# Perceiver block: cross-attention, selective state-space scan, routed mixture of experts

A Trainium2 kernel in raw Bass, and a series of changes to it. Each change is traced through the code, then its result is given.

The kernel handles four groups of four sequences: each group goes through cross-attention over a context, then projections and a convolution, then a selective scan of `NS` = 16 state steps, and the experts follow at the end. SyncE issues the DMAs, TensorE fills the PSUM banks, ScalarE and VectorE evacuate them, ScalarE computes the decays into the two slots of `dA`, and VectorE runs the scan steps, the norms and the routing. For all but the last group, the scan steps of group `g` are spread over the attention and projections of group `g + 1`, with `LEAD` placing steps before the eight attention units and `TAIL` after them. The rows for each step pass through `bc_dram` into the two slots of `bcs`. Counting semaphores order everything: `bc_in` and `da_rdy` feed a step, `scan_rd` and `step_done` release its slots, and `a_full`/`a_free` and `d_full`/`d_free` hand PSUM banks back and forth.

## The inputs

The reference program's inputs, by name, type and shape:

~~~text
x: float32 [16, 64, 512]
ctx_1024: float32 [16, 512, 512]
L0_xattn_Wq: float32 [512, 512]
L0_xattn_bq: float32 [512]
L0_xattn_Wk: float32 [512, 512]
L0_xattn_bk: float32 [512]
L0_xattn_Wv: float32 [512, 512]
L0_xattn_bv: float32 [512]
L0_attn_x_proj_w: float32 [1024, 512]
L0_attn_dt_proj_w: float32 [1024, 512]
L0_attn_dt_proj_b: float32 [1024]
L0_attn_A_log: float32 [1024, 16]
L0_attn_D: float32 [1024]
L0_attn_B_proj_w: float32 [16, 512]
L0_attn_C_proj_w: float32 [16, 512]
L0_attn_conv_w: float32 [1024, 1, 4]
L0_attn_conv_b: float32 [1024]
L0_attn_out_proj_w: float32 [512, 1024]
L0_ffn_gate_weight: float32 [16, 512]
L0_ffn_e_bias: float32 [16]
L0_ffn_gate_proj: float32 [16, 256, 512]
L0_ffn_up_proj: float32 [16, 256, 512]
L0_ffn_down_proj: float32 [16, 512, 256]
~~~

## The kernel

This version passes the check below. Parts that the changes do not touch are left out, as marked.

~~~python
from contextlib import ExitStack
import concourse.bass as bass
from concourse import mybir
ALU = mybir.AluOpType
ACT = mybir.ActivationFunctionType
F32 = mybir.dt.float32
F32R = mybir.dt.float32r
AX_X = mybir.AxisListType.X
P = 128
D = 512
DC = D // P
T = 64
NB = 16
S_CTX = 512
KEYS = S_CTX // 2
KC = KEYS // P
G = 4
GB = NB // G
GT = GB * T
NT = GT // P
NU = 2 * GB
TI = T // 2
H = 8
DH = D // H
Q = H * TI
QB = Q // P
DI = 1024
NBK = DI // P
NS = 16
SW = NBK * GT
TAPS = 4
E = 16
TOPK = 4
I = 256
IC = I // P
NG = 4
PIECES = 2
RAW = 5
CA = G - 1
JA = E * CA
JOBS = JA + E
SCAN_FROM = 4
SCAN_JOBS = 39
OUT_JOB = SCAN_FROM + SCAN_JOBS + 1
BK_PER_NORM = 512 // (NT * P)
EPS = 1e-5
RESET = 1e30
C_BQ = 0
C_BV = C_BQ + DC
C_DTB = C_BV + DC
C_CW = C_DTB + NBK
C_CB = C_CW + NBK * TAPS
C_D = C_CB + NBK
C_A = C_D + NBK
C_BK = C_A + NBK * NS
C_EB = C_BK + DC * H
C_T4 = C_EB + E
C_T16 = C_T4 + NG * NG
C_ID = C_T16 + E * E
C_END = C_ID + P
def job(j):
    return (j // CA, j // CA, j % CA) if j < JA else (E + j - JA, j - JA, G - 1)
def first_job(c):
    return c if c < CA else JA
def x_item(j):
    return j + 2 * min(j + 1, CA) + (2 if j >= JA else 0)
def y_item(j):
    return j + (1 if j >= OUT_JOB else 0)
def last_job(k):
    return CA * (k + 1) - 1 if k < E else JA + k - E
# ... lines 71 to 77 left out
SCAN_PARTS = 4
STATS_UNIT = 3
def scan_parts(j):
    return [(q // SCAN_PARTS, q % SCAN_PARTS) for q in range(SCAN_PARTS, NS * SCAN_PARTS)
            if SCAN_FROM + (q - SCAN_PARTS) * SCAN_JOBS // ((NS - 1) * SCAN_PARTS) == j]
def perceiver_block(nc, x, ctx_t, ctx_n, wq_t, wk, wv_t, xp_t, dt_t, bc_t, ow_t, gate_t,
                    eg_t, eu_t, ed_t, params, bc_dram, out):
    with ExitStack() as es:
        def sb(name, cols, dtype=F32, stack=es):
            return stack.enter_context(nc.sbuf_tensor(name, [P, cols], dtype))
        def sem(name):
            return es.enter_context(nc.semaphore(name))
# ... lines 90 to 93 left out
        sb8 = nrm_[0:H, 0:NU * Q].rearrange("p (u h i) -> p u h i", u=NU, h=H)
        bcT = nrm_[0:2 * NS, 0:GT]
        comb_ = sb("comb", G * NT * E)
        xT_ = sb("normed_t", DC * GT)
# ... lines 98 to 124 left out
        with ExitStack() as early:
# ... lines 126 to 137 left out
            XP = GB * (T + TAPS - 1)
            xi_ = sb("conv_in", 2 * 2 * XP, stack=early)
            xi = [xi_[:, s * 2 * XP:(s + 1) * 2 * XP].rearrange("p (k t) -> p k t", t=T + TAPS - 1) for s in range(2)]
            bcw_ = sb("bc_weights", DC * 2 * NS, stack=early)
            bcw = bcw_[:, :].rearrange("p (c n) -> p c n", c=DC)
            QT_ = sb("queries_ctx", NU * DC * Q, stack=early)
            QT = QT_[:, :].rearrange("p (u c q) -> p u c q", u=NU, c=DC)
            dtw = QT_[:, 0:4096].rearrange("p (c n) -> p c n", c=DC)
            xp = QT_[:, 4096:8192].rearrange("p (c n) -> p c n", c=DC)
            sp_tmp = QT_[:, 0:SW]
            th_tmp = QT_[:, SW:2 * SW]
        del_s = [del_0[:, :], del_1[:, :]]
# ... lines 150 to 152 left out
        def gate_up_slot(s):
            return [[sb(f"w_{n}{p}_{s}", 1024, F32R)[:, :].rearrange("p (c i) -> p c i", c=DC) for p in range(PIECES)]
                    for n in ("hi", "lo")]
        def input_slot(s):
            return [sb(f"x_{n}_{s}", DC * GT, F32R)[:, :] for n in ("hi", "lo")]
        def down_slot(s):
            return sb(f"w_down_{s}", IC * D)[:, :].rearrange("p (i d) -> p i d", i=IC)
# ... lines 160 to 169 left out
        bank = [es.enter_context(nc.psum_tensor(f"bank{i}", [P, 512], F32)) for i in range(8)]
        X = [(bank[0], bank[1]), (bank[2], bank[3])]
        Y = [(bank[4], bank[5]), (bank[6], bank[7])]
# ... lines 173 to 188 left out
        out_done = sem("out_done")
        act_step = sem("act_step")
        dve_step = sem("dve_step")
        aexp = sem("a_exp")
# ... lines 193 to 202 left out
        q_full = sem("ctx_queries_full")
        q_free = sem("ctx_queries_copied")
        s_full = sem("scores_full")
        nm_rdy = sem("neg_max_ready")
        p_exp = sem("probs_exp")
        sum_rdy = sem("sum_inverted")
        p_nrm = sem("probs_normed")
        t_full = sem("probsT_full")
        t_copied = sem("probsT_copied")
        x1_rdy = sem("attn_added")
        bc_rdy = sem("bc_ready")
        conv_done = sem("conv_done")
        sp_rdy = sem("softplus_ready")
        tanh_rdy = sem("tanh_ready")
        dl_rdy = sem("delta_ready")
        ys_rdy = sem("y_started")
        da_rdy = sem("decay_ready")
        scan_rd = sem("decay_read")
        step_done = sem("scan_step_done")
        w_hi_rdy = sem("w_hi_ready")
        w_rdy = sem("w_split")
        xt_rdy = sem("experts_x_t_ready")
        xm_rdy = sem("experts_x_split")
        lg_rdy = sem("logits_ready")
        x_full = sem("x_pair_full")
        x_free = sem("x_pair_free")
        th_rdy = sem("tanh_gate_ready")
        h_rdy = sem("hidden_ready")
        y_full = sem("y_pair_full")
        y_free = sem("y_pair_free")
        out_rdy = sem("out_ready")
        SOFT = 2
        TAIL = 2
        LEAD = 4
        NORM_A = DC // BK_PER_NORM
        QPAIRS = DC * DC // 2
        ATTN_A = DC + 2 * NU + DC
        PROJ_A = 1 + NBK
        GROUP_A = 2 * NORM_A + ATTN_A + PROJ_A
        CONV_JOBS = [NORM_A + ATTN_A + NORM_A + 1 + NBK // 2 + g * GROUP_A for g in range(G)]
        class Count:
            n = 0
        def ctx_read(n):
            return NORM_A + n // NU * GROUP_A + DC + 2 * (n % NU + 1)
        block = es.enter_context(nc.Block())
        @block.sync
        def _(sp):
            def load_ctx_t(n):
                if n < G * NU:
                    if n >= 2:
                        sp.wait_ge(s_full, n - 1)
                    sp.dma_start(ctxT[n % 2], ctx_t[n // 2, n % 2].rearrange("(c p) k -> p c k", p=P))\
                      .then_inc(ctxT_in[n % 2], 16)
            def load_ctx_n(n):
                if n < G * NU:
                    if n >= 2:
                        sp.wait_ge(a_full, ctx_read(n - 2))
                    rows = ctx_n[n // 2].rearrange("(j p two) d -> two p j d", p=P, two=2)
                    sp.dma_start(ctxN[n % 2], rows[n % 2]).then_inc(ctxN_in[n % 2], 16)
            def load_proj(g):
                sp.wait_ge(x1_rdy, g + 1)
                sp.dma_start(dtw, dt_t.rearrange("(c p) n -> p c n", p=P)).then_inc(dtw_in, 16)
                sp.dma_start(xp, xp_t.rearrange("(c p) n -> p c n", p=P)).then_inc(xpw_in, 16)
            def store_bc(g):
                sp.wait_ge(bc_rdy, g + 1)
                sp.dma_start(bc_dram[g], bcT).then_inc(bc_out, 16)
                sp.wait_ge(bc_out, 16 * (g + 1))
            def load_bc(k):
                if k >= 2:
                    sp.wait_ge(step_done, k - 1)
                src = bc_dram[k // NS].rearrange("(w s) t -> s w t", w=2)[k % NS]
                sp.dma_start(bcs[k % 2], src.unsqueeze(0).to_broadcast([P, 2, GT])).then_inc(bc_in[k % 2], 16)
            def load_raw(q):
# ... lines 276 to 292 left out
            def store_out(first, end, ready):
                sp.wait_ge(out_rdy, ready)
                sp.dma_start(out[first * P:end * P].rearrange("(n p) d -> p n d", p=P), xs[:, first:end, :])\
                  .then_inc(out_done, 16)
            sp.dma_start(par[:, :], params).then_inc(par_in, 16)
            x_v = x.rearrange("(n p) d -> p n d", p=P)
            sp.dma_start(xs[:, 0:NT, :], x_v[:, 0:NT, :]).then_inc(x_in, 16)
            sp.dma_start(wq, wq_t.rearrange("(c p) e -> p c e", p=P)).then_inc(wq_in, 16)
            sp.dma_start(wkt, wk.rearrange("(c p) e -> p c e", p=P)).then_inc(wk_in, 16)
            load_ctx_t(0)
            load_ctx_t(1)
            load_ctx_n(0)
            sp.dma_start(wv, wv_t.rearrange("(c p) e -> p c e", p=P)).then_inc(wv_in, 16)
            sp.dma_start(xs[:, NT:, :], x_v[:, NT:, :]).then_inc(xr_in, 16)
            sp.dma_start(bcw, bc_t.rearrange("(c p) e -> p c e", p=P)).then_inc(sw_in, 16)
            sp.dma_start(gwt, gate_t.rearrange("(c p) e -> p c e", p=P)).then_inc(sw_in, 16)
            sp.dma_start(ow, ow_t.rearrange("(k p) d -> p k d", p=P)).then_inc(ow_in, 16)
            for n in range(1, NU + 1):
                load_ctx_t(n + 1)
                load_ctx_n(n)
            load_proj(0)
            store_bc(0)
            load_bc(0)
            load_bc(1)
            for g in range(G - 1):
                for s in range(LEAD):
                    load_bc(g * NS + s + 2)
                for k in range(NU):
                    n = (g + 1) * NU + k + 1
                    load_ctx_t(n + 1)
                    load_ctx_n(n)
                    load_bc(g * NS + LEAD + k + 2)
                for s in range(LEAD + NU + 2, LEAD + NU + TAIL + 2):
                    load_bc(g * NS + s)
                load_proj(g + 1)
                for s in range(LEAD + NU + TAIL + 2, NS):
                    load_bc(g * NS + s)
                if g + 1 == G - 1:
                    load_raw(0)
                    load_raw(1)
                    load_raw(2)
                    load_down(0)
                store_bc(g + 1)
                load_bc((g + 1) * NS)
                load_bc((g + 1) * NS + 1)
            for q in range(3, RAW + PIECES):
                load_raw(q)
            load_down(1)
            load_bc((G - 1) * NS + 2)
            for j in range(-1, JOBS):
                for k, p in splits(j):
                    load_raw(k * PIECES + p + RAW)
                if j >= 1 and last_job(job(j - 1)[0]) == j - 1:
                    load_down(job(j - 1)[0] + 2)
                for state, part in scan_parts(j):
                    if part == SCAN_PARTS - 1 and state + 2 < NS:
                        load_bc((G - 1) * NS + state + 2)
            store_out(0, CA * NT, 1)
            store_out(CA * NT, G * NT, 2)
            sp.wait_ge(out_done, 32)
        @block.tensor
        def _(pe):
            ja, jd, norms = Count(), Count(), Count()
            def job_a():
                if ja.n >= 2:
                    pe.wait_ge(a_free, ja.n - 1)
                ja.n += 1
                return bank[6 + (ja.n - 1) % 2]
            def job_d():
                if jd.n >= 2:
                    pe.wait_ge(d_free, jd.n - 1)
                jd.n += 1
                return bank[4 + (jd.n - 1) % 2]
# ... lines 366 to 375 left out
            def attn_prep(g):
                if g == 0:
                    pe.wait_ge(wq_in, 16)
                pe.wait_ge(a_free, ja.n)
                for m in range(DC):
                    b = job_a()
                    for c in range(DC):
                        mm = pe.matmul(b[:, 0:GT], wq[:, c, m * P:(m + 1) * P], xT[:, c, :],
                                       start=(c == 0), stop=(c == DC - 1))
                    mm.then_inc(a_full, 1)
                pe.wait_ge(a_free, ja.n)
                b = job_d()
                for m in range(DC):
                    mm = pe.matmul(b[0:H, 0:GT], par[:, C_BK + m * H:C_BK + (m + 1) * H], qT[:, m, :],
                                   start=(m == 0), stop=(m == DC - 1))
                mm.then_inc(d_full, 1)
                if g == 0:
                    pe.wait_ge(wk_in, 16)
                for c in range(DC):
                    for mp in range(DC // 2):
                        n = g * QPAIRS + c * DC // 2 + mp
                        if n >= 2:
                            pe.wait_ge(q_free, n - 1)
                        pair = X[n % 2]
                        for k in range(2):
                            m = 2 * mp + k
                            for hh in range(2):
                                r = slice(hh * DH, (hh + 1) * DH)
                                mm = pe.matmul(pair[hh][:, k * GT:(k + 1) * GT], wkt[r, m, c * P:(c + 1) * P],
                                               qT[r, m, :], start=True, stop=True)
                        mm.then_inc(q_full, 1)
                pe.wait_ge(q_free, (g + 1) * QPAIRS)
                pe.wait_ge(sb8_rdy, g + 1)
# ... lines 409 to 469 left out
            def projections(g):
                if g == 0:
                    pe.wait_ge(sw_in, 32)
                pe.wait_ge(a_free, ja.n)
                b = job_a()
                for c in range(DC):
                    mm = pe.matmul(b[0:2 * NS, 0:GT], bcw[:, c, :], xT[:, c, :], start=(c == 0), stop=(c == DC - 1))
                mm.then_inc(a_full, 1)
                for w, landed in ((dtw, dtw_in), (xp, xpw_in)):
                    pe.wait_ge(landed, 16 * (g + 1))
                    for k in range(0, NBK, 2):
                        b = job_a()
                        for kk in range(2):
                            for c in range(DC):
                                mm = pe.matmul(b[:, kk * GT:(kk + 1) * GT], w[:, c, (k + kk) * P:(k + kk + 1) * P],
                                               xT[:, c, :], start=(c == 0), stop=(c == DC - 1))
                        mm.then_inc(a_full, 1)
            def out_proj(g):
                if g == 0:
                    pe.wait_ge(ow_in, 16)
                pe.wait_ge(step_done, NS * (g + 1))
                for t in range(NT):
                    b = job_d()
# ... lines 493 to 496 left out
            def x_pair(n):
                if n >= 2:
                    pe.wait_ge(x_free, n - 1)
                return X[n % 2]
            def prepare(c):
                n = x_item(first_job(c)) - 2
                b = x_pair(n)
                norms.n += 1
                pe.wait_ge(nrm_rdy, norms.n)
                for k in range(DC):
                    for t in range(NT):
                        o = (k % BK_PER_NORM * NT + t) * P
                        mm = pe.transpose(b[k // BK_PER_NORM][:, o:o + P], nrm[:, (c + 1) % 2 * NT + t, k * P:(k + 1) * P], ident)
                mm.then_inc(x_full, 1)
                b = x_pair(n + 1)
                pe.wait_ge(xt_rdy, c + 1)
                for t in range(NT):
                    for k in range(DC):
                        mm = pe.matmul(b[0][:, t * E:(t + 1) * E], xT[:, k, t * P:(t + 1) * P], gwt[:, k, :],
                                       start=(k == 0), stop=(k == DC - 1))
                mm.then_inc(x_full, 1)
            def split_matmul(o, w, x, chunks):
                terms = [(a, b, k) for a, b in ((0, 0), (0, 1), (1, 0)) for k in range(chunks)]
                for q, (a, b, k) in enumerate(terms):
                    mm = pe.matmul(o, w[a](k), x[b](k), start=(q == 0), stop=(q == len(terms) - 1))
                return mm
            def gate_up(j):
# ... lines 524 to 534 left out
            def y_pair(n):
                if n >= 2:
                    pe.wait_ge(y_free, n - 1)
                return Y[n % 2]
# ... lines 539 to 551 left out
            def last_out_proj():
                b = y_pair(y_item(OUT_JOB) - 1)
                pe.wait_ge(step_done, NS * G)
                for t in range(NT):
                    for k in range(NBK):
# ... lines 557 to 585 left out
        def _(act):
            ja, chain, norms = Count(), Count(), Count()
            def step(ins):
                chain.n += 1
                ins.then_inc(act_step, 1)
                act.wait_ge(act_step, chain.n)
            def job_a():
                ja.n += 1
                act.wait_ge(a_full, ja.n)
                return bank[6 + (ja.n - 1) % 2]
# ... lines 596 to 606 left out
            def attn_prep(g):
                for m in range(DC):
                    b = job_a()
                    o = qT[:, m, :].rearrange("p (b two i) -> p b i two", two=2, i=TI)
                    act.activation(o, b[:, 0:GT].rearrange("p (b i two) -> p b i two", two=2, i=TI), ACT.Identity,
                                   bias=par[:, C_BQ + m:C_BQ + m + 1], scale=DH ** -0.5).then_inc(a_free, 1)
                lead = list(range(2, LEAD + 2)) if g > 0 else []
                if len(lead) > DC:
                    scan_decay(g - 1, lead.pop(0))
                for c in range(DC):
                    q = QT[:, :, c, :].rearrange("p u (mp k hh i) -> p mp hh k u i", mp=2, k=2, hh=2)
                    for mp in range(DC // 2):
                        n = g * QPAIRS + c * DC // 2 + mp
                        act.wait_ge(q_full, n + 1)
                        for hh in range(2):
                            ins = act.activation(q[:, mp, hh], X[n % 2][hh][:, :].rearrange("p (k u i) -> p k u i", k=2, u=NU),
                                                 ACT.Copy)
                        ins.then_inc(q_free, 1)
                    if lead:
                        scan_decay(g - 1, lead.pop(0))
                assert not lead
            def exps(n):
                act.wait_ge(nm_rdy, n + 1)
                if n >= 2:
                    act.wait_ge(t_full, n - 1)
                for qb in range(QB):
                    ins = act.activation(prob[n % 2][:, qb, :], bank[n % 2][:, qb * KEYS:(qb + 1) * KEYS], ACT.Exp,
                                         bias=nmax[:, n % 2 * QB + qb:n % 2 * QB + qb + 1],
                                         accum_out=rsum[:, n % 2 * QB + qb:n % 2 * QB + qb + 1])
                ins.then_inc(p_exp, 1)
            def normalise(n):
                act.wait_ge(sum_rdy, n + 1)
                for qb in range(QB):
                    ins = act.activation(prob[n % 2][:, qb, :], prob[n % 2][:, qb, :], ACT.Copy,
                                         scale=rsum[:, n % 2 * QB + qb:n % 2 * QB + qb + 1])
                ins.then_inc(p_nrm, 1)
            def keep_ctx(k):
# ... lines 644 to 652 left out
                   .then_inc(t_copied, 1)
            def attn_end():
                for m in range(DC):
                    b = job_a()
                    o = qT[:, m, :].rearrange("p (b i two) -> p b i two", two=2, i=TI)
                    act.activation(o, b[:, 0:GT].rearrange("p (b two i) -> p b i two", two=2, i=TI), ACT.Identity,
                                   bias=par[:, C_BV + m:C_BV + m + 1]).then_inc(a_free, 1)
            def proj_bc(g):
                b = job_a()
                act.activation(bcT, b[0:2 * NS, 0:GT], ACT.Copy).then_inc(a_free, 1)
                act.wait_ge(a_free, ja.n)
                act.nop().then_inc(bc_rdy, 1)
            def proj_dt(g, k0):
                b = job_a()
                for k in range(2):
                    ins = act.activation(dlt[g % 2][:, k0 + k, :], b[:, k * GT:(k + 1) * GT], ACT.Identity,
                                         bias=par[:, C_DTB + k0 + k:C_DTB + k0 + k + 1])
                ins.then_inc(a_free, 1)
            def proj_x(g, k0):
                n = g * NBK // 2 + k0 // 2
                b = job_a()
                act.wait_ge(pad_rdy, 1)
                if n >= 2:
                    act.wait_ge(conv_done, n - 1)
                act.activation(xi[n % 2][:, :, TAPS - 1:], b[:, :].rearrange("p (k t) -> p k t", t=T), ACT.Copy)
                for kk in range(2):
                    k = k0 + kk
                    w = C_CW + k * TAPS + TAPS - 1
                    ins = act.activation(u[g % 2][:, k, :], b[:, kk * GT:(kk + 1) * GT], ACT.Identity,
                                         bias=par[:, C_CB + k:C_CB + k + 1], scale=par[:, w:w + 1])
                ins.then_inc(a_free, 1)
            def softplus(g):
                act.wait_ge(a_free, CONV_JOBS[g])
                step(act.activation(sp_tmp, del_s[g % 2], ACT.Abs))
                step(act.activation(sp_tmp, sp_tmp, ACT.Exp, scale=-1.0))
                act.activation(sp_tmp, sp_tmp, ACT.Ln, bias=1.0).then_inc(sp_rdy, 1)
            def silu(g):
                act.wait_ge(conv_done, (g + 1) * NBK // 2)
                act.activation(th_tmp, u_s[g % 2], ACT.Tanh, scale=0.5).then_inc(tanh_rdy, 1)
            def y_start(g):
                act.wait_ge(dl_rdy, g + 1)
                if g > 0:
                    act.wait_ge(d_full, (g + 1) * (1 + NT) + g * NT)
                for k in range(NBK):
                    ins = act.activation(acc[:, k, :], th_tmp[:, k * GT:(k + 1) * GT], ACT.Copy,
                                         scale=par[:, C_D + k:C_D + k + 1])
                ins.then_inc(ys_rdy, 1)
                act.wait_ge(ys_rdy, g + 1)
            def scan_decay(g, j, first=0, end=NBK):
                n = g * NS + j
                if j == 0 and first == 0:
                    act.wait_ge(dl_rdy, g + 1)
                if n >= 2 and first == 0:
                    act.wait_ge(scan_rd, n - 1)
                for k in range(first, end):
                    c = C_A + k * NS + j
                    ins = act.activation(dA[n % 2][:, k * GT:(k + 1) * GT], dlt[g % 2][:, k, :], ACT.Exp,
                                         scale=par[:, c:c + 1])
                if end == NBK:
                    ins.then_inc(da_rdy, 1)
            def attention_units(g):
                for k in range(NU):
                    n = g * NU + k
                    if n == STATS_UNIT:
                        norm_std((G - 1) * NT, mv1_, rstd1, NT)
                    exps(n)
                    if g > 0:
                        scan_decay(g - 1, LEAD + k + 2, 0, NBK // 2)
                    normalise(n)
                    if k >= 1:
                        keep_ctx(k - 1)
                    if g > 0:
                        scan_decay(g - 1, LEAD + k + 2, NBK // 2)
                    copy_probs(n)
                keep_ctx(NU - 1)
# ... lines 728 to 731 left out
                    act.wait_ge(x_full, x_item(last_job(k - 2)) + 1)
                act.activation(w_gu[k % 2][0][p].rearrange("p c i -> p (c i)"), raw[q % RAW], ACT.Copy).then_inc(w_hi_rdy, 1)
            def prepare(c):
                n = x_item(first_job(c)) - 2
                act.wait_ge(x_full, n + 1)
                for k in range(2):
                    ins = act.activation(xT_[:, k * 512:(k + 1) * 512], X[n % 2][k][:, :], ACT.Copy)
                    ins = act.activation(xm[c % CA][0][:, k * 512:(k + 1) * 512], X[n % 2][k][:, :], ACT.Copy)
                ins.then_inc(xt_rdy, 1)
                if c + 1 < CA:
                    norm_std(NT)
                act.wait_ge(x_full, n + 2)
                act.activation(lgs[c], X[(n + 1) % 2][0][:, 0:NT * E], ACT.Exp, scale=-1.0).then_inc(lg_rdy, 1)
            def gate_tanh(j):
                n = x_item(j)
                act.wait_ge(x_full, n + 1)
                if j >= 2:
                    act.wait_ge(y_full, y_item(j - 2) + 1)
                act.activation(hid[j % 2], X[n % 2][0][:, :], ACT.Tanh, scale=0.5).then_inc(th_rdy, 1)
            def projections(g):
                late = list(range(LEAD + NU + TAIL + 1, NS)) if g > 0 else []
                norm_std(NT)
                if g + 1 == G:
                    norm_std(NT)
                norm_copy(xT, NT)
                proj_bc(g)
                for k in range(0, NBK, 2):
                    proj_dt(g, k)
                    if late:
                        scan_decay(g - 1, late.pop(0))
                assert not late
                if SOFT == 0:
                    softplus(g)
                for k in range(0, NBK, 2):
                    proj_x(g, k)
                    if k == 2 * (SOFT - 1):
                        softplus(g)
                if g == G - 1:
                    prepare(0)
                    for p in range(PIECES):
                        split_hi(0, p)
                silu(g)
                if g + 1 < G:
                    norm_copy(xT, NT)
            act.wait_ge(par_in, 16)
            act.activation(par[:, C_A:C_A + NBK * NS], par[:, C_A:C_A + NBK * NS], ACT.Exp).then_inc(aexp, 1)
            act.wait_ge(ones_rdy, 1)
            norm_std(NT, mv1_, rstd1)
            norm_copy(xT, NT)
            attn_prep(0)
            attention_units(0)
            attn_end()
            projections(0)
            for g in range(G - 1):
                scan_decay(g, 0)
                scan_decay(g, 1)
                y_start(g)
                attn_prep(g + 1)
                attention_units(g + 1)
                for s in range(LEAD + NU + 2, LEAD + NU + TAIL + 1):
                    scan_decay(g, s)
                attn_end()
                projections(g + 1)
            scan_decay(G - 1, 0)
            scan_decay(G - 1, 1)
            y_start(G - 1)
            for j in range(-1, JOBS):
                if j >= 0 and j + 1 < JOBS and first_job(job(j + 1)[2]) == j + 1:
                    prepare(job(j + 1)[2])
                if j == -1:
                    gate_tanh(0)
                for k, p in splits(j):
                    split_hi(k, p)
                if 0 < j + 1 < JOBS:
                    gate_tanh(j + 1)
                if j == -1:
                    scan_decay(G - 1, 2)
                if j == OUT_JOB + 1:
                    norm_std(NT)
                for state, part in scan_parts(j):
                    if part == 1 and state + 2 < NS:
                        scan_decay(G - 1, state + 2)
        @block.vector
        def _(dve):
            jd, chain, norms, stats = Count(), Count(), Count(), Count()
            def step(ins):
                chain.n += 1
                ins.then_inc(dve_step, 1)
                dve.wait_ge(dve_step, chain.n)
            def job_d():
                jd.n += 1
                dve.wait_ge(d_full, jd.n)
                return bank[4 + (jd.n - 1) % 2]
# ... lines 825 to 833 left out
            def norm_apply(tile0, slot, var=mv_, std=rstd, first=0):
                for t in range(NT):
                    q = first + t
                    ins = dve.tensor_scalar(nrm[:, slot + t, :], xs[:, tile0 + t, :], var[:, 2 * q:2 * q + 1],
                                            std[:, q:q + 1], ALU.subtract, ALU.mult)
                norms.n += 1
                ins.then_inc(nrm_rdy, 1)
                dve.wait_ge(nrm_rdy, norms.n)
            def norm(tile0, slot):
                norm_stats(tile0, NT)
                norm_apply(tile0, slot)
            def key_bias(g):
                b = job_d()
                dve.wait_ge(bc_out, 16 * g) if g else None
                v = b[0:H, 0:GT].rearrange("p (u i) -> p u i", u=NU).unsqueeze(2).to_broadcast([H, NU, H, TI])
                m = ident[0:H, 0:H].unsqueeze(1).unsqueeze(3).to_broadcast([H, NU, H, TI])
# ... lines 850 to 852 left out
            def neg_max(n):
                dve.wait_ge(s_full, n + 1)
                dve.tensor_reduce(nmax[:, n % 2 * QB:(n % 2 + 1) * QB],
                                  bank[n % 2][:, :].rearrange("p (b k) -> p b k", b=QB), AX_X, ALU.max,
                                  negate=True).then_inc(nm_rdy, 1)
            def add_tiles(g):
                for t in range(NT):
                    b = job_d()
                    tile = xs[:, g * NT + t, :]
                    dve.tensor_tensor(tile, tile, b[:, :], ALU.add).then_inc(d_free, 1)
                dve.wait_ge(d_free, jd.n)
            def conv(g, k0):
                n = g * NBK // 2 + k0 // 2
                dve.wait_ge(a_free, CONV_JOBS[g] + k0 // 2 + 1)
                for q in range(TAPS - 1):
                    for kk in range(2):
                        k = k0 + kk
                        v = u[g % 2][:, k, :].rearrange("p (b t) -> p b t", b=GB)
                        w = par[:, C_CW + k * TAPS + q:C_CW + k * TAPS + q + 1]
                        src = xi[n % 2][:, kk * GB:(kk + 1) * GB, q:q + T]
                        ins = dve.scalar_tensor_tensor(out=v, in0=src, scalar=w, in1=v, op0=ALU.mult, op1=ALU.add)
                    if q < TAPS - 2:
                        step(ins)
                ins.then_inc(conv_done, 1)
            def scan_inputs(g):
                d = del_s[g % 2]
                dve.wait_ge(sp_rdy, g + 1)
                step(dve.scalar_tensor_tensor(out=d, in0=d, scalar=0.0, in1=sp_tmp, op0=ALU.max, op1=ALU.add))
                dve.wait_ge(tanh_rdy, g + 1)
                step(dve.scalar_tensor_tensor(out=th_tmp, in0=th_tmp, scalar=1.0, in1=u_s[g % 2],
                                              op0=ALU.add, op1=ALU.mult))
                step(dve.scalar_tensor_tensor(out=u_s[g % 2], in0=th_tmp, scalar=0.5, in1=d,
                                              op0=ALU.mult, op1=ALU.mult))
                first = dlt[g % 2].rearrange("p k (b t) -> p (k b) t", t=T)[:, :, 0:1]
                dve.memset(first, RESET).then_inc(dl_rdy, 1)
                dve.wait_ge(dl_rdy, g + 1)
            def invert_sums(n):
                dve.wait_ge(p_exp, n + 1)
                rs = rsum[:, n % 2 * QB:(n % 2 + 1) * QB]
                dve.reciprocal(rs, rs).then_inc(sum_rdy, 1)
            def scan_step(g, j, unit=None, parts=range(SCAN_PARTS)):
                n = g * NS + j
                h = hs_[:, :]
                h3 = h.rearrange("p (k t) -> p k t", k=NBK)
                bs, cs = (bcs[n % 2][:, w, :].unsqueeze(1).to_broadcast([P, NBK, GT]) for w in range(2))
                if 0 in parts:
                    dve.wait_ge(bc_in[n % 2], 16 * (n // 2 + 1))
                    step(dve.tensor_tensor(h3, u[g % 2], bs, ALU.mult))
                if unit is not None:
                    invert_sums(unit)
                if 1 in parts:
                    dve.wait_ge(da_rdy, n + 1)
                    dve.tensor_tensor_scan(h, dA[n % 2], h, 0.0, ALU.mult, ALU.add).then_inc(scan_rd, 1)
                    dve.wait_ge(scan_rd, n + 1)
                if 2 in parts:
                    step(dve.tensor_tensor(h3, h3, cs, ALU.mult))
                if 3 in parts:
                    if j == 0:
                        dve.wait_ge(ys_rdy, g + 1)
                    dve.tensor_tensor(acc_[:, :], acc_[:, :], h, ALU.add).then_inc(step_done, 1)
                    dve.wait_ge(step_done, n + 1)
            def rank(out, v, n, tie):
                gt = rk1[:, 0:NT * n * n].rearrange("p (t i j) -> p t i j", t=NT, i=n)
                eq = rk2[:, 0:NT * n * n].rearrange("p (t i j) -> p t i j", t=NT, i=n)
                for t in range(NT):
                    mine = v[:, t, :].unsqueeze(2).to_broadcast([P, n, n])
                    other = v[:, t, :].unsqueeze(1).to_broadcast([P, n, n])
                    dve.tensor_tensor(gt[:, t], other, mine, ALU.is_gt)
                    ins = dve.tensor_tensor(eq[:, t], other, mine, ALU.is_equal)
                step(ins)
                ties = tie.unsqueeze(1).to_broadcast([P, NT, n * n])
                flat = [r[:, 0:NT * n * n].rearrange("p (t q) -> p t q", t=NT) for r in (rk1, rk2)]
                step(dve.tensor_tensor(flat[1], flat[1], ties, ALU.mult))
                step(dve.tensor_tensor(flat[0], flat[0], flat[1], ALU.add))
                step(dve.tensor_reduce(out, rk1[:, 0:NT * n * n].rearrange("p (r j) -> p r j", j=n), AX_X, ALU.add))
            def prepare_norm(c):
                if c == 1:
                    dve.wait_ge(bc_out, 16 * G)
                norm(c * NT, (c + 1) % 2 * NT)
            def prepare_input(c):
                n = x_item(first_job(c)) - 2
                dve.wait_ge(xt_rdy, c + 1)
                for k in range(2):
                    v = slice(k * 512, (k + 1) * 512)
                    ins = dve.tensor_tensor(xm[c % CA][1][:, v], X[n % 2][k][:, :], xm[c % CA][0][:, v], ALU.subtract)
                ins.then_inc(x_free, 1)
                dve.wait_ge(x_free, n + 1)
                dve.nop().then_inc(xm_rdy, 1)
            def free_logits(c):
                dve.wait_ge(lg_rdy, c + 1)
                dve.nop().then_inc(x_free, 1)
            def route(c):
                lg = lgs[c]
                tie4, tie16 = par[:, C_T4:C_T4 + NG * NG], par[:, C_T16:C_T16 + E * E]
                eb = par[:, C_EB:C_EB + E].unsqueeze(1).to_broadcast([P, NT, E])
                step(dve.tensor_scalar(sc, lg, 1.0, None, ALU.add))
                step(dve.reciprocal(sc, sc))
                tiles = lambda v: v.rearrange("p (t e) -> p t e", t=NT)
# ... lines 951 to 961 left out
                rank(m[1], tiles(m[0]), NG, tie4)
                step(dve.tensor_scalar(m[1], m[1], 2.0, None, ALU.is_lt))
                step(dve.tensor_tensor(f, f, m[1].unsqueeze(2).to_broadcast([P, NT * NG, E // NG]), ALU.mult))
                rank(lg, tiles(sfc), E, tie16)
                step(dve.tensor_scalar(lg, lg, float(TOPK), None, ALU.is_lt))
                step(dve.tensor_tensor(sc, sc, lg, ALU.mult))
                den = gs[:, 0:NT]
                step(dve.tensor_reduce(den, tiles(sc), AX_X, ALU.add))
                step(dve.tensor_scalar(den, den, 1e-20, None, ALU.add))
                step(dve.reciprocal(den, den))
                step(dve.tensor_scalar(den, den, 0.5, None, ALU.mult))
                step(dve.tensor_tensor(tiles(comb_[:, c * NT * E:(c + 1) * NT * E]), tiles(sc), den.unsqueeze(2).to_broadcast([P, NT, E]), ALU.mult))
            def split_lo(k, p):
# ... lines 975 to 1010 left out
            dve.wait_ge(par_in, 16)
            step(dve.tensor_scalar(par[:, C_BQ:C_BQ + DC], par[:, C_BQ:C_BQ + DC], DH ** -0.5, None, ALU.mult))
            step(dve.tensor_scalar(par[:, C_D:C_D + NBK], par[:, C_D:C_D + NBK], 0.5, None, ALU.mult))
            dve.wait_ge(aexp, 1)
            step(dve.tensor_scalar(par[:, C_A:C_A + NBK * NS], par[:, C_A:C_A + NBK * NS], -1.0, None, ALU.mult))
            dve.wait_ge(x_in, 16)
            norm_stats(0, NT, mv1_, rstd1)
            norm_apply(0, 0, mv1_, rstd1)
            key_bias(0)
            for k in range(NU):
                if k == STATS_UNIT:
                    dve.wait_ge(xr_in, 16)
                    norm_stats(NT, (G - 1) * NT, mv1_, rstd1, NT)
                neg_max(k)
                invert_sums(k)
            add_tiles(0)
            dve.nop().then_inc(x1_rdy, 1)
            norm(0, 0)
            norm_apply(NT, NT, mv1_, rstd1, NT)
            for k in range(0, NBK, 2):
                conv(0, k)
            scan_inputs(0)
            scan_step(0, 0, parts=(0, 1, 2))
            scan_step(0, 0, parts=(3,))
            for g in range(G - 1):
                for s in range(LEAD):
                    if s == LEAD - 2:
                        key_bias(g + 1)
                    if s > 0:
                        scan_step(g, s)
                for k in range(NU):
                    n = (g + 1) * NU + k
                    neg_max(n)
                    scan_step(g, LEAD + k, n)
                for s in range(TAIL):
                    scan_step(g, LEAD + NU + s)
                add_tiles(g + 1)
                dve.nop().then_inc(x1_rdy, 1)
                norm((g + 1) * NT, 0)
                if g + 2 < G:
                    norm_apply((g + 2) * NT, NT, mv1_, rstd1, (g + 2) * NT)
                else:
                    prepare_norm(0)
                for s in range(LEAD + NU + TAIL, NS):
                    scan_step(g, s)
                for k in range(0, NBK, 2):
                    conv(g + 1, k)
                if g + 2 == G:
                    prepare_input(0)
                    prepare_norm(1)
                    for p in range(PIECES):
                        split_lo(0, p)
                    free_logits(0)
                scan_inputs(g + 1)
                scan_step(g + 1, 0, parts=(0, 1, 2))
                add_tiles(g)
                if g + 2 == G:
                    hidden(0)
                scan_step(g + 1, 0, parts=(3,))
            for j in range(-1, JOBS):
                if j >= 0 and j + 1 < JOBS and first_job(job(j + 1)[2]) == j + 1:
                    c = job(j + 1)[2]
                    prepare_input(c)
                    if c + 1 < CA:
                        prepare_norm(c + 1)
                    free_logits(c)
                for k, p in splits(j):
                    split_lo(k, p)
                if 0 < j + 1 < JOBS:
                    hidden(j + 1)
                if j - 1 == OUT_JOB:
                    add_last_scan()
                    prepare_norm(G - 1)
                if j >= 1:
                    if first_job(job(j - 1)[2]) == j - 1:
                        route(job(j - 1)[2])
                    add_expert(j - 1)
                if j - 1 == JA - 1:
                    dve.nop().then_inc(out_rdy, 1)
                for state, part in scan_parts(j):
                    scan_step(G - 1, state, parts=(part,))
            add_expert(JOBS - 1)
            dve.nop().then_inc(out_rdy, 1)
def kernel(**inputs):
# ... lines 1095 to 1098 left out
    def cols(v, n):
        return v.reshape(n, P, -1).transpose(1, 0, 2).reshape(P, -1)
# ... lines 1101 to 1125 left out
    for name, v in data.items():
        v = np.ascontiguousarray(v)
        arrays[f"in_{name}"] = v
        args.append(nc.dram_tensor(f"in_{name}", v.shape, F32, kind="ExternalInput").ap())
    args.append(nc.dram_tensor("bc_scratch", (G, 2 * NS, GT), F32, kind="Internal").ap())
    args.append(nc.dram_tensor("out_0", (G * GT, D), F32, kind="ExternalOutput").ap())
# ... lines 1132 to 1135 left out
~~~

## The check

Each version is built for the chip and then run in the instruction-level simulator with its race detector on. The run must end, and the outputs must be finite and agree with the reference within bounds. A version can fail by a data race (a PSUM bank conflict among them), a semaphore race, a deadlock, NaN or inf, wrong values, a read of memory that it has not written, or a refusal by the build. The simulator fills memory that was never written with NaN and refuses most reads of bytes that still belong to an earlier tile.

## Change 1, to the kernel above

This one passes the check and is taken as given; a later change starts from it.

~~~diff
--- before.py
+++ after.py
@@ -322,7 +322,7 @@
                     load_ctx_t(n + 1)
                     load_ctx_n(n)
                     load_bc(g * NS + LEAD + k + 2)
-                for s in range(LEAD + NU + 2, LEAD + NU + TAIL + 2):
+                for s in range(LEAD + NU + 2, min(NS, LEAD + NU + TAIL + 2)):
                     load_bc(g * NS + s)
                 load_proj(g + 1)
                 for s in range(LEAD + NU + TAIL + 2, NS):
@@ -788,7 +788,7 @@
                 y_start(g)
                 attn_prep(g + 1)
                 attention_units(g + 1)
-                for s in range(LEAD + NU + 2, LEAD + NU + TAIL + 1):
+                for s in range(LEAD + NU + 2, min(NS, LEAD + NU + TAIL + 1)):
                     scan_decay(g, s)
                 attn_end()
                 projections(g + 1)
~~~

## Change 2, to the kernel above

~~~diff
--- before.py
+++ after.py
@@ -232,8 +232,8 @@
         y_free = sem("y_pair_free")
         out_rdy = sem("out_ready")
         SOFT = 2
-        TAIL = 2
-        LEAD = 4
+        TAIL = 1
+        LEAD = 5
         NORM_A = DC // BK_PER_NORM
         QPAIRS = DC * DC // 2
         ATTN_A = DC + 2 * NU + DC
~~~

The change raises `LEAD` from 4 to 5 and lowers `TAIL` from 2 to 1, moving one scan step from after the attention units to before them. Two things are to be checked: whether the fifth entry of `lead` in `attn_prep` is issued without `scan_rd` and `q_full` waiting on each other, and whether `load_bc`, `scan_decay` and `scan_step` each cover all `NS` steps once in order.

With `LEAD` at 5, `lead` holds steps 2 to 6, five entries against the `DC` = 4 turns of the loop over `c`. `if len(lead) > DC:` issues step 2 before the first `act.wait_ge(q_full, n + 1)`. That decay waits for the group's first `scan_rd`, which VectorE raises in `scan_step(g, 0)`; this scan takes decay 0, issued before `y_start(g)`, and nothing from `q_full`. The four pops issue steps 3 to 6 and wait for scans 1 to 4, whose decays stand earlier on ScalarE. Scan 3 follows `key_bias(g + 1)`, whose `d_full` matmul TensorE issues ahead of its pair loop. The two semaphores therefore form no circle.

After steps 0 and 1, `load_bc` takes 2 to 6, 7 to 14, then 15 from `range(15, 16)`. `scan_decay` takes 0 and 1, 2 to 6, 7 to 14, nothing from `range(15, 15)`, and 15 from `late`. `scan_step` takes 0, 1 to 4, 5 to 12, 13, then 14 and 15. Each list is 0 to 15 in order, so every count names its own step.

Verdict: it passes the check.

Result: the version passed the check.

## Change 3, on top of change 2

~~~diff
--- before.py
+++ after.py
@@ -232,7 +232,7 @@
         y_free = sem("y_pair_free")
         out_rdy = sem("out_ready")
         SOFT = 2
-        TAIL = 1
+        TAIL = 2
         LEAD = 5
         NORM_A = DC // BK_PER_NORM
         QPAIRS = DC * DC // 2
@@ -322,7 +322,7 @@
                     load_ctx_t(n + 1)
                     load_ctx_n(n)
                     load_bc(g * NS + LEAD + k + 2)
-                for s in range(LEAD + NU + 2, LEAD + NU + TAIL + 2):
+                for s in range(LEAD + NU + 2, min(NS, LEAD + NU + TAIL + 2)):
                     load_bc(g * NS + s)
                 load_proj(g + 1)
                 for s in range(LEAD + NU + TAIL + 2, NS):
~~~

The change raises `TAIL` from 1 to 2 with `LEAD` at 5 and caps the `load_bc` loop ahead of `load_proj(g + 1)` at `NS`. Two things are to be checked: whether the uncapped `scan_decay` loop ahead of `attn_end()` stays within the group's `NS` steps, and whether `load_bc` raises `bc_in` once for each step that `scan_step` consumes.

Ahead of that loop ScalarE has issued steps 0 and 1, 2 to 6 from `lead`, and 7 to 14 from the eight units. The loop is now `range(15, 16)`: one call, using columns `C_A + k * NS + 15`, the last of each block's sixteen. `late` starts at 16 and is empty, so `da_rdy` rises sixteen times per group. The step-15 decay waits for scan 13. VectorE runs that in its `TAIL` loop from decay 13, issued at unit 6, and needs nothing from `attn_end()`. The loop stays inside the group.

SyncE loads 0 and 1, then 2 to 6, 7 to 14, and the capped loop is `range(15, min(16, 17))`, which is 15 alone. The loop after `load_proj(g + 1)` is `range(17, 16)`, empty. That makes eight loads for each slot of `bcs`. VectorE consumes 0, 1 to 4, 5 to 12, 13 and 14, then 15. In group 0, step 15 waits for `bc_in[1]` at 128, the eighth odd load. That load waits only for step 13, which precedes `add_tiles(g + 1)`.

Verdict: it passes the check.

Result: the version passed the check.

## Change 4, on top of change 2

~~~diff
--- before.py
+++ after.py
@@ -232,7 +232,7 @@
         y_free = sem("y_pair_free")
         out_rdy = sem("out_ready")
         SOFT = 2
-        TAIL = 1
+        TAIL = 3
         LEAD = 5
         NORM_A = DC // BK_PER_NORM
         QPAIRS = DC * DC // 2
~~~

The change raises `TAIL` from 1 to 3 while `LEAD` stays 5 and the loop bounds stay as written. Two things are to be checked: whether the `scan_decay` loop ahead of `attn_end()` addresses only the group's `NS` decay columns and raises `da_rdy` once per step, and whether the `load_bc` loop ahead of `load_proj(g + 1)` loads only rows already stored in `bc_dram`.

The decay loop ahead of `attn_end()` is now `range(15, 17)`, so it calls `scan_decay(g, 16)`. The column is `C_A + k * NS + j`; with `j` = 16 and `k` = 7 it is `C_A + 128`, which is `C_BK`. The lines that make the decay rates negative cover only the 128 columns from `C_A`; `C_BK` holds key-bias weights, which those lines leave as they are. `scan_inputs` has set the first column of each sequence in `dlt` to `RESET`, 1e30. A positive weight times 1e30 sends `ACT.Exp` to infinity. `da_rdy` also gets a seventeenth increment.

The load loop is `range(15, 18)`, so `load_bc(16)` reads `bc_dram[1]` before `store_bc(1)`, a second fault. It waits for `step_done` at 15, after parts 2 and 3 of step 14. The stray decay waits only for `scan_rd` at 15, raised by part 1. By the Trainium skill's VectorE page those two 2048-column fp32 passes take about 4.6 µs; by its ScalarE page eight 256-column activations take at most about 3.9 µs. The infinity is met first.

Verdict: it produces NaN or inf.

Result: the version produced NaN or inf.

~~~text
NonfiniteError: dt.float32@delta_even_set+1792:[[2048, 128], [1, 256]]_acted has 144 nonfinite elements, 0.439453125%
~~~

## Change 5, on top of change 1

~~~diff
--- before.py
+++ after.py
@@ -232,7 +232,7 @@
         y_free = sem("y_pair_free")
         out_rdy = sem("out_ready")
         SOFT = 2
-        TAIL = 2
+        TAIL = 4
         LEAD = 4
         NORM_A = DC // BK_PER_NORM
         QPAIRS = DC * DC // 2
~~~

The change raises `TAIL` from 2 to 4 with `LEAD` at 4, so every remaining scan step of a group runs before `add_tiles(g + 1)`. Two things are to be checked: whether `load_bc`, `scan_decay` and `scan_step` still cover each of the `NS` steps once, and whether the last `scan_decay` ahead of `attn_end()` gets its `scan_rd` count from steps that need nothing `attn_end` produces.

`LEAD + NU + TAIL` is now 16. After 0 and 1, SyncE loads 2 to 5, 6 to 13, then `range(14, min(16, 18))`, which is 14 and 15; the loop after `load_proj(g + 1)` is `range(18, 16)`, empty. ScalarE issues decays 0 and 1, 2 to 5 from `lead`, 6 to 13 from the units, then `range(14, min(16, 17))`, again 14 and 15; `late` starts at 17 and is empty. VectorE runs 0, 1 to 3, 4 to 11, and 12 to 15 in its `TAIL` loop; the last loop is `range(16, 16)`. All three lists are 0 to 15 once each.

The decay of step 15 waits for scan 13. Scan 13 takes decay 13, issued at unit 7, and the row of `load_bc` 13, which waits for step 11 of the unit loop. Both come before `attn_end()`. Step 15 takes decay 15, also ahead of `attn_end()`, and load 15, which waits for step 13 and is issued before SyncE waits on `x1_rdy`. No step in the `TAIL` loop needs anything that `attn_end` produces.

Verdict: it passes the check.

Result: the version passed the check.
